# A change to a kernel

A Trainium2 kernel in raw Bass. Each change is traced through the code before it is run; then its result is given, and at the end why.

## The inputs

From the reference program:

~~~python
kernel_name = 'mk_seq_preln_d4_jaxref_r8_2dfd1f'
~~~

The reference program's inputs, by name, type and shape:

~~~text
L0_attn_x: float32 [4, 1024, 128]
L0_attn_Wq: float32 [128, 128]
L0_attn_Wk: float32 [128, 128]
L0_attn_Wv: float32 [128, 128]
L0_attn_Wb: float32 [128, 8]
L0_attn_ln_w: float32 [128]
L0_attn_ln_b: float32 [128]
L0_ffn_W1: float32 [128, 512]
L0_ffn_b1: float32 [512]
L0_ffn_quantum_phases: float32 [512]
L0_ffn_quantum_weights_real: float32 [512]
L0_ffn_quantum_weights_imag: float32 [512]
L0_ffn_W2: float32 [512, 128]
L0_ffn_b2: float32 [128]
L1_attn_W_Q: float32 [128, 128]
L1_attn_W_KV: float32 [128, 256]
L1_attn_W1: float32 [128, 128]
L1_attn_b1: float32 [128]
L1_attn_W2: float32 [128, 128]
L1_attn_b2: float32 [128]
L1_ffn_gate_w: float32 [128, 8]
L1_ffn_gate_b: float32 [8]
L1_ffn_expert_w: float32 [8, 128, 128]
L1_ffn_expert_b: float32 [8, 128]
L2_attn_Wq: float32 [128, 128]
L2_attn_bq: float32 [128]
L2_attn_Wk: float32 [128, 128]
L2_attn_bk: float32 [128]
L2_attn_Wv: float32 [128, 1024]
L2_attn_bv: float32 [1024]
L2_attn_gamma: float32 [128]
L2_attn_beta: float32 [128]
L2_ffn_W_r: float32 [128, 128]
L2_ffn_W_k: float32 [128, 128]
L2_ffn_W_v: float32 [128, 128]
L2_ffn_mu_r: float32 [128]
L2_ffn_mu_k: float32 [128]
L3_attn_q_w: float32 [128, 128]
L3_attn_k_w: float32 [128, 128]
L3_attn_v_w: float32 [128, 128]
L3_attn_out_w: float32 [128, 128]
L3_attn_out_b: float32 [128]
L3_ffn_w_gate: float32 [8, 128]
L3_ffn_w1: float32 [8, 128, 64]
L3_ffn_w2: float32 [8, 64, 128]
L3_ffn_w3: float32 [8, 128, 64]
L3_ffn_sw1: float32 [128, 128]
L3_ffn_sw2: float32 [128, 128]
L3_ffn_sw3: float32 [128, 128]
L3_ffn_expert_bias: float32 [8]
~~~

## The kernel

This version passes the check below. Parts that the changes do not touch are left out, as marked.

~~~python
from contextlib import ExitStack
from math import log, pi
import numpy as np
import concourse.bass as bass
from concourse import mybir
LAYERS = (0, 1, 2, 3, 4, 5, 6, 7)
F32 = mybir.dt.float32
BF16 = mybir.dt.bfloat16
F16 = mybir.dt.float16
I32 = mybir.dt.int32
ALU = mybir.AluOpType
ACT = mybir.ActivationFunctionType
AXX = mybir.AxisListType.X
P = 128
B, S, D = 4, 1024, 128
NT = B * S // P
GROUP = 4
GT = GROUP * P
# ... lines 19 to 21 left out
class Chain:
    def __init__(self, eng, sem):
        self.eng, self.sem, self.n = eng, sem, 0
    def do(self, ins):
        ins.then_inc(self.sem, 1)
        self.n += 1
    def sync(self):
        self.eng.wait_ge(self.sem, self.n)
# ... lines 30 to 32 left out
    def restart(self):
        if self.n:
            self.sync()
            self.eng.sem_clear(self.sem)
        self.n = 0
class Core:
    def __init__(self, nc, ctx, dram):
        self.nc, self.ctx, self.dram = nc, ctx, dram
        self.layer_sems = None
        self.sem_ctx = None
        self.programs = {e: [] for e in ("sync", "tensor", "scalar", "vector", "gpsimd")}
        self.X = self.sb("X", [P, NT, D])
        self.XT = self.sb("XT", [P, B * S])
        self.ident = self.sb("ident", [P, P])
        self.ident16 = self.sb("ident16", [P, P], BF16)
        self.mhalf = self.sb("mhalf", [P, P])
        self.ones_row = self.sb("ones_row", [1, P])
        self.psum = ctx.enter_context(nc.psum_tensor("psum", [P, 8, 512], F32))
        self.consts_in = self.sem("consts_in")
        self.ident16_in = self.sem("ident16_in")
        self.held = self.sem("held")
        self.layer_done = self.sem("layer_done")
        self.layers = 0
        self.free = []
        self.stats = self.sb("row_stats", [P, NT, 6])
        self.mv = self.sb("row_mv", [P, NT, 2])
        self.var = self.sb("row_var", [P, NT])
        self.rstd = self.sb("row_rstd", [P, NT])
        self.varied = self.sem("varied")
        self.rooted = self.sem("rooted")
        self.pieces = 0
        self.opening = None
        self.early = None
# ... lines 66 to 80 left out
    def plain(self, eng):
        eng.sem_inc(self.held, 1)
# ... lines 83 to 87 left out
class Early:
    def __init__(self, k, tag, pieces):
        self.k, self.pieces, self.first = k, pieces, k.pieces
        self.own, self.n = k.sem(f"{tag}_early_own"), 0
        k.pieces += len(pieces)
        k.early = self
    def place(self, x, j):
        first, step, count = self.pieces[j]
        return x[:, first:first + step * (count - 1) + 1:step]
    def tiles(self, j):
        first, step, count = self.pieces[j]
# ... lines 99 to 122 left out
def layer_norm(k, tag, twice=False, affine=None, affine_in=None, place=None, second_vector=None):
# ... lines 124 to 203 left out
    def scalar(a):
# ... lines 205 to 207 left out
        def normalise(g):
# ... lines 209 to 212 left out
            nc.scalar.activation(xn[z][:, MINE, :], k.X[:, t, :], ACT.Identity, scale=rstd[:, t:t + 1],
                                 bias=shift[:, t:t + 1]).then_inc(ready_a[z], 1)
        normalise(0)
        for g in range(NG):
# ... lines 217 to 220 left out
            dst = k.XT[:, g * GT:(g + 1) * GT]
# ... lines 222 to 233 left out
    k.add(vector=vector, tensor=tensor, scalar=scalar, gpsimd=gpsimd)
# ... lines 235 to 242 left out
    last = count // 2 - 1
# ... lines 244 to 246 left out
def sine_ffn(k):
    nc, d, ctx = k.nc, k.dram, k.layer_ctx
    FF = d["L0_ffn_W1"].shape[1]
    NF = FF // P
    w1 = k.sb("sf_w1", [P, FF], ctx=ctx)
    w2 = k.sb("sf_w2", [P, NF, D], ctx=ctx)
    cols = k.sb("sf_cols", [P, 4, NF], ctx=ctx)
# ... lines 254 to 269 left out
    xt = layer_norm(k, "sf")
# ... lines 271 to 408 left out
    k.add(vector=vector, scalar=scalar, tensor=tensor, gpsimd=gpsimd)
def delta_net(k):
    nc, d, ctx = k.nc, k.dram, k.layer_ctx
    H = d["L0_attn_Wb"].shape[1]
    HD = D // H
    C = P // B
    HC = C // 2
    NCH = S // C
    Q = 4
# ... lines 418 to 428 left out
    R = k.sb("dn_R", [P, NCH, 2, D], ctx=ctx)
# ... lines 430 to 435 left out
    def take(*shape):
        size = int(np.prod(shape))
        at = arena[:, place[0]:place[0] + size]
        place[0] += size
        names = "abcde"[:len(shape)]
        return at.rearrange(f"p ({' '.join(names)}) -> p {' '.join(names)}", **{n: s for n, s in zip(names, shape)}) if len(shape) > 1 else at
# ... lines 442 to 453 left out
    X = [take(2, D) for _ in range(3)]
# ... lines 455 to 464 left out
    om = nc.dram_tensor("dn_om", (B, S, D), F32, kind="Internal").ap()
    kst = nc.dram_tensor("dn_kst", (NB, 2, NC8, B, C, HP * HC), F32, kind="Internal").ap()
    pst = nc.dram_tensor("dn_pst", (NCH, B, C, 2, HP * C), F32, kind="Internal").ap()
    tst = nc.dram_tensor("dn_tst", (NCH, B, C, 2, HP * C), F32, kind="Internal").ap()
# ... lines 469 to 484 left out
    ws_in, v_in, s_in, state_in, low_v, vs_in, o_out = map(sem, ("ws_in", "v_in", "s_in", "state_in", "low_v", "vs_in", "o_out"))
# ... lines 486 to 488 left out
    xt = layer_norm(k, "dn", place=lambda i, g: XTc[:, g * (NCH // 2):(g + 1) * (NCH // 2), bass.ds(i, 1), :].rearrange("p c o t -> p c (o t)"))
    early = Early(k, "dn", [(m, M, B) for m in range(M)])
    bank = lambda n: k.psum[:, n, :]
# ... lines 492 to 495 left out
        for dst, src in ((wqkv, "dn_wqkv"), (lnw, "dn_lnw"), (lnb, "dn_lnb"), (consts, "dn_consts")):
            s.dma_start(dst[:, :], d[src]).then_inc(w_in, 16)
    k.first_loads(loads)
    def sync(s):
        def store_t(g):
            s.wait_ge(tx_in, 2 * (g + 1))
            for z in range(2):
                dst = tst[g * NC8:(g + 1) * NC8, :, :, z, :].rearrange("c b (y t) e -> (c b y) t e", y=2)
                s.dma_start(dst, T32[z * (P // 2):(z + 1) * (P // 2), :, :, :].rearrange("p t h s -> p t (h s)")).then_inc(t_stored[g], 16)
        def load(m):
            s.wait_ge(t_stored[m // 2], 32)
            s.wait_ge(p_stored[m % 2], stores(m))
            if m >= 2:
                s.wait_ge(xa_out, Q * (m - 1))
                s.wait_ge(pv_done, Q * (m - 1))
            s.dma_start(macro(Tt[m % 2]), of_macro(tst, m)).then_inc(t_loaded[m % 2], 16)
            s.dma_start(macro(Pm[m % 2]), of_macro(pst, m)).then_inc(p_loaded[m % 2], 16)
        for m in range(M):
# ... lines 514 to 519 left out
            for b2, z, part in rows:
                dst = kst[g, z, at, b2::2, :, :].rearrange("q a t e -> t q a e")
                s.dma_start(dst, KKst[m % 2][part, :, :, :].rearrange("p (q a) h t -> p q a (h t)", q=Q)).then_inc(k_stored[m % 2], 16)
            s.wait_ge(p_in, 2 * (m + 1))
            for b2, z, part in rows:
                dst = pst[m * Q:(m + 1) * Q, b2::2, :, z, :].rearrange("q a t e -> t q a e")
# ... lines 526 to 535 left out
        for m in range(M):
# ... lines 537 to 541 left out
            for b in range(B):
                dst = om[b, m * P:(m + 1) * P, :].rearrange("(q t) e -> t q e", q=Q)
# ... lines 544 to 687 left out
    def scalar(a):
# ... lines 689 to 715 left out
        def gram_low(m):
# ... lines 717 to 719 left out
            for y in range(2):
                src = k.psum[:, 4 + 2 * y:6 + 2 * y, :].rearrange("p g (a e x) -> p g a e x", e=2, x=C)[:, :, :, 1, 0:HC]
                dst = KKst[m % 2][:, :, 2 * y:2 * y + 2, :].rearrange("p a g t -> p g a t")
# ... lines 723 to 774 left out
        c_ = Chain(p, p_own)
# ... lines 776 to 831 left out
    def vector(v):
        c_ = Chain(v, own)
# ... lines 834 to 851 left out
        def gram_out(m):
            if m >= 2:
                v.wait_ge(p_stored[m % 2], stores(m - 2))
            for y in range(2):
                v.wait_ge(kk_low, 2 * m + y + 1)
                src = k.psum[:, 4 + 2 * y:6 + 2 * y, :].rearrange("p g (a e x) -> p g a e x", e=2, x=C)
                for g in range(2):
                    dst = KKst[m % 2][:, :, 2 * y + g, :]
                    nc.vector.scalar_tensor_tensor(dst, src[:, g, :, 1, HC:C], upper_half[:, 1:2], dst, ALU.mult, ALU.add).then_inc(kk_in, 1)
                dst = Pst[m % 2][:, :, 2 * y:2 * y + 2, :].rearrange("p a g t -> p g a t")
# ... lines 862 to 977 left out
    k.add(sync=sync, vector=vector, scalar=scalar, tensor=tensor, gpsimd=gpsimd)
def channel_mix(k):
# ... lines 980 to 983 left out
    part = [k.sb(f"cm_part{q}", [P, GT], ctx=ctx) for q in range(2)]
# ... lines 985 to 996 left out
    xt = layer_norm(k, "cm")
# ... lines 998 to 1001 left out
        for dst, src in ((wr, "cm_wr"), (wk, "cm_wk"), (wv, "cm_wv"), (mu, "cm_mu")):
# ... lines 1003 to 1079 left out
    k.add(vector=vector, scalar=scalar, tensor=tensor, gpsimd=gpsimd)
def dense_experts(k):
# ... lines 1082 to 1106 left out
    xt = layer_norm(k, "de")
# ... lines 1108 to 1111 left out
        for dst, src in ((gw, "L1_ffn_gate_w"), (gb, "de_gb"), (ew, "de_ew"), (eb, "L1_ffn_expert_b")):
# ... lines 1113 to 1120 left out
    def gpsimd(p):
# ... lines 1122 to 1124 left out
        with p.Fori(0, NG // 2) as i:
            for g in range(2):
# ... lines 1127 to 1129 left out
                nc.gpsimd.tensor_copy(stage[g][:, :], k.XT[:, bass.ds(i * 2 * GT + g * GT, GT)]).then_inc(staged2[g], 1)
        for g in range(NG):
            early.roots(p, g)
    def tensor(t):
# ... lines 1134 to 1145 left out
        def bias(n, i, g):
# ... lines 1147 to 1165 left out
        def body(n, i, g, more=True):
# ... lines 1167 to 1172 left out
    def scalar(a):
        with a.Fori(0, NG // 2) as i:
            for g in range(2):
                a.wait_ge(xt[g], i + 2)
                a.wait_ge(gated[g], i + 1)
                k.plain(a)
                nc.scalar.copy(stage[g][:, :], k.XT[:, bass.ds(i * 2 * GT + g * GT, GT)]).then_inc(staged[g], 1)
# ... lines 1180 to 1185 left out
    def vector(v):
        c = Chain(v, own)
        v.wait_ge(w_in, 64)
        with v.Fori(0, NG // 2) as i:
            for g in range(2):
                v.wait_ge(gated[g], i + 2)
                nc.vector.tensor_tensor(lg[:, bass.ds(i * 2 * GROUP + g * GROUP, GROUP), :],
                                        k.psum[:, g, 0:GROUP * E].rearrange("p (n e) -> p n e", e=E),
                                        gb[:, :].unsqueeze(1).to_broadcast([P, GROUP, E]), ALU.add).then_inc(taken[g], 1)
# ... lines 1195 to 1198 left out
        nc.vector.tensor_tensor(lg[:, :, :], lg[:, :, :], wide(m), ALU.subtract).then_inc(centred, 1)
# ... lines 1200 to 1208 left out
        v.sem_inc(weighed, 1)
        c.restart()
        def add_bias(n, i, g):
# ... lines 1212 to 1215 left out
            v.sem_inc(biased[g], 1)
        def add_experts(n, i, g, more=True):
            for pair in range(GROUP // 2):
                for h in range(HALVES):
# ... lines 1220 to 1232 left out
                    v.sem_inc(summed[h], 1)
            v.sem_inc(wst_free[g], 1)
# ... lines 1235 to 1241 left out
    k.add(vector=vector, scalar=scalar, tensor=tensor, gpsimd=gpsimd)
def test_time_mlp(k):
# ... lines 1244 to 1248 left out
    NCH = S // T
    SWEEPS = 3
    R = 3 * P
# ... lines 1252 to 1257 left out
    earlier = k.sb("tt_earlier", [P, P], ctx=ctx)
# ... lines 1259 to 1272 left out
    bank = lambda n: k.psum[:, n, :]
# ... lines 1274 to 1276 left out
    xt = layer_norm(k, "tt")
    early = Early(k, "tt", [(g * GROUP, 1, GROUP) for g in range(NG)])
    xt_v = k.XT[:, :].rearrange("p (b c t) -> p b c t", b=B, c=NCH)
    def loads(s):
        if layer:
            s.wait_ge(k.layer_done, layer)
        for dst, src in ((wkv, "L1_attn_W_KV"), (wq, "tt_wq"), (w0, "tt_w0"), (earlier, "tt_earlier"), (ones, "tt_ones")):
            s.dma_start(dst[:, :], d[src]).then_inc(w_in, 16)
    k.first_loads(loads)
    class Run:
        def __init__(self, tag, sweeps):
            names = ("staged", "kv_psum", "kv_in", "gram", "gm_in", "h", "sig", "a", "gate", "p", "pm", "y", "dy", "q", "qm",
                     "da", "dh", "turned", "rows", "grads1", "grads2", "weights1", "weights2", "own", "p_own")
            self.sweeps = sweeps
            (self.staged, self.kv_psum, self.kv_in, self.gram, self.gm_in, self.h, self.sig, self.a, self.gate, self.p,
             self.pm, self.y, self.dy, self.q, self.qm, self.da, self.dh, self.turned, self.rows, self.grads1, self.grads2, self.weights1, self.weights2,
             self.own, self.p_own) = (k.sem(f"tt{tag}_{n}") for n in names)
# ... lines 1294 to 1300 left out
        def each(self, eng, c, sweep):
            N = self.sweeps
# ... lines 1303 to 1366 left out
        def scalar(self, a):
            def take_kv(c, g):
                a.wait_ge(self.kv_psum, c + 1)
                nc.scalar.copy(kv[g][:, :], bank(PREP)[:, 0:R]).then_inc(self.kv_in, 1)
            def body(c, g, more):
                def sweep(n, m, s):
                    a.wait_ge(self.h, n + 1)
                    nc.scalar.activation(sg[:, :], bank(HB)[:, 0:P], ACT.Sigmoid, bias=b1).then_inc(self.sig, 1)
# ... lines 1375 to 1380 left out
                    nc.scalar.mul(r[:, 2 * P:R], bank(TB)[:, 0:P], -ETA).then_inc(self.rows, 1)
                self.each(a, c, sweep)
            self.chunks(a, lambda: take_kv(0, 0), body)
        def gpsimd(self, p):
            c_ = Chain(p, self.p_own)
            def put_stage(c, g):
                k.plain(p)
                nc.gpsimd.tensor_copy(stage[g][:, :, :], xt_v[:, :, bass.ds(c, 1), :]).then_inc(self.staged, 1)
            def body(c, g, more):
                def sweep(n, m, s):
# ... lines 1391 to 1399 left out
                    p.sem_inc(self.gate, 1)
                self.each(p, c, sweep)
            self.chunks(p, lambda: put_stage(0, 0), body)
        def vector(self, v):
# ... lines 1404 to 1408 left out
            def body(c, g, more):
                def sweep(n, m, s):
# ... lines 1411 to 1418 left out
                    nc.vector.scalar_tensor_tensor(dyT[:, :], bank(YB)[:, 0:P], b2, kv[g][:, P:2 * P], ALU.add, ALU.subtract).then_inc(self.dy, 1)
# ... lines 1420 to 1439 left out
    class Lagged:
        def __init__(self):
            names = ("staged", "kv_psum", "kv_in", "gram", "gm_in", "h", "sig", "a", "t_own", "p", "pm", "y", "dy", "q", "qm", "da", "dh",
                     "turned_a", "turned_dy", "rows_a", "rows_dy", "grads1", "grads2", "weights1", "weights2", "p_own")
            (self.staged, self.kv_psum, self.kv_in, self.gram, self.gm_in, self.h, self.sig, self.a, self.t_own, self.p, self.pm, self.y,
             self.dy, self.q, self.qm, self.da, self.dh, self.turned_a, self.turned_dy, self.rows_a, self.rows_dy, self.grads1, self.grads2,
             self.weights1, self.weights2, self.p_own) = (k.sem(f"ttf_{n}") for n in names)
            self.table = k.sem("ttf_table")
            self.sp, self.judged = k.free_sem("ttf_sp"), k.free_sem("ttf_judged")
# ... lines 1449 to 1515 left out
        def scalar(self, a):
            nc.scalar.activation(sgq[0][0:1, 0:1], k.mhalf[0:1, 0:1], ACT.Sigmoid).then_inc(self.table, 1)
            a.wait_ge(self.table, 1)
            def take_kv(c, g):
                a.wait_ge(self.kv_psum, c + 1)
                nc.scalar.copy(kv[g][:, :], bank(PREP)[:, 0:R]).then_inc(self.kv_in, 1)
            def body(c, g, more):
                for s in range(SWEEPS):
# ... lines 1524 to 1526 left out
                    nc.scalar.activation(sg[:, :], bank(HB)[:, 0:P], ACT.Sigmoid, bias=b1).then_inc(self.sig, 1)
# ... lines 1528 to 1537 left out
        def gpsimd(self, p):
            c_ = Chain(p, self.p_own)
            def put_stage(c, g):
                k.plain(p)
                nc.gpsimd.tensor_copy(stage[g][:, :, :], xt_v[:, :, bass.ds(c, 1), :]).then_inc(self.staged, 1)
            def body(c, g, more):
# ... lines 1544 to 1552 left out
                p.sem_inc(self.judged, 1)
# ... lines 1554 to 1562 left out
            p.sem_inc(self.judged, 1)
        def vector(self, v):
# ... lines 1565 to 1568 left out
            def body(c, g, more):
                for s in range(SWEEPS):
# ... lines 1571 to 1577 left out
                    nc.vector.tensor_tensor(sp[:, :], sg[:, :], tsp[:, :], ALU.subtract).then_inc(self.sp, 1)
# ... lines 1579 to 1581 left out
                    nc.vector.scalar_tensor_tensor(dyT[:, :], bank(YB)[:, 0:P], b2, kv[g][:, P:2 * P], ALU.add, ALU.subtract).then_inc(self.dy, 1)
# ... lines 1583 to 1613 left out
    def vector_judge(v):
# ... lines 1615 to 1621 left out
        v.sem_inc(summed, 1)
# ... lines 1623 to 1638 left out
    def vector(v):
        vector_judge(v)
        v.sem_inc(settle, 1)
# ... lines 1642 to 1666 left out
    def tensor(t):
# ... lines 1668 to 1676 left out
        def hidden(g):
# ... lines 1678 to 1680 left out
            nc.tensor.matmul(bank(2 + z), wq1[:, :], k.XT[:, g * GT:(g + 1) * GT], start=True, stop=True).then_inc(hq[z], 1)
# ... lines 1682 to 1696 left out
    def scalar(a):
# ... lines 1698 to 1702 left out
        for g in range(NG):
# ... lines 1704 to 1707 left out
            nc.scalar.activation(sgq[z][:, :], bank(2 + z), ACT.Sigmoid, bias=b1).then_inc(sq[z], 1)
    def gpsimd(p):
        for g in range(2):
            p.wait_ge(xt[g], NG // 2 + 1)
        nc.gpsimd.memset(dsum[:, :], 0.0).then_inc(zeroed, 1)
        nc.gpsimd.memset(vsum[:, :], 0.0).then_inc(zeroed, 1)
        p.wait_ge(zeroed, 2)
        fast.gpsimd(p)
        branch(p, exact.gpsimd)
        for g in range(NG):
# ... lines 1718 to 1725 stand in the diff
        return self.i * per + (self.c // 3) * per + add
    def at(self, ahead):
        return Head(self.i, self.c + ahead)
def attention(k, tag, H, HD, blocked):
    nc, d, ctx = k.nc, k.dram, k.layer_ctx
    BLOCK = 64
    N = B * H
    V1 = HD + 1
    NTB = S // P
    HALF = S // 2
    NBL = S // BLOCK
    LEAD = 13 if blocked else 12
    RT = 32
    KR = 6 * HD
    copies = (0, 64) if KR <= 64 else (0,)
# ... lines 1741 to 1746 stand in the diff
    last_heads = 2 + (N - 4) % 3
    rounds = (N - first_heads - last_heads) // 3
    w = {n: k.sb(f"{tag}_w{n}", [P, D], ctx=ctx) for n in "qkv"}
    bias = k.sb(f"{tag}_bias", [P, 2], ctx=ctx) if not blocked else None
    gamma_beta = k.sb(f"{tag}_gamma_beta", [P, 2], ctx=ctx) if not blocked else None
    bv_row = k.sb(f"{tag}_bv_row", [1, D], ctx=ctx) if not blocked else None
    parts = {n: [k.sb(f"{tag}_p{n}{g}", [P, 3, GT], BF16, ctx=ctx) for g in range(2)] for n in "qk"}
    rest = {n: [k.sb(f"{tag}_r{n}{g}", [P, GT], ctx=ctx) for g in range(2)] for n in "qk"}
    vall = k.sb(f"{tag}_vall", [P, N, NTB, V1], ctx=ctx)
    vh = [k.sb(f"{tag}_vh{g}", [P, NTB, RT], ctx=ctx) for g in range(3)]
    qs = [k.sb(f"{tag}_qs{g}", [P, S], BF16, ctx=ctx) for g in range(3)]
    ks = [k.sb(f"{tag}_ks{g}", [P, S], BF16, ctx=ctx) for g in range(3)]
    QU = S // 4
# ... lines 1760 to 1770 left out
    corr = [k.sb(f"{tag}_corr{g}", [P, NTB], ctx=ctx) for g in range(3)]
    den = k.sb(f"{tag}_den", [P, NTB], ctx=ctx)
    recip = k.sb(f"{tag}_recip", [P, NTB], ctx=ctx) if not blocked else None
    recips = [k.sb(f"{tag}_recip{g}", [P, NTB], ctx=ctx) for g in range(3)] if blocked else None
    onorm = [k.sb(f"{tag}_onorm{g}", [P, NTB, HD], ctx=ctx) for g in range(3)]
# ... lines 1776 to 1781 stand in the diff
    projected, v_in, stored = many("projected", 2), many("v_in", 2, True), many("stored", 2, True)
    upper_in, rest_in, middle_in, split = many("upper_in", 2), many("rest_in", 2, True), many("middle_in", 2), many("split", 2)
    loaded, m_in = many("loaded", 3), many("m_in", 3, True)
    a_own = mk("a_own")
    if blocked:
        key_loaded, prev_in, den_in, recip_in = many("key_loaded", 3), mk("prev_in"), mk("den_in"), mk("recip_in")
    else:
        bias_out, bias_in = mk("bias_out"), mk("bias_in")
    rows_in, rows_free = many("rows_in", 2), many("rows_free", 2, True)
# ... lines 1791 to 1797 left out
    if not blocked:
        wv_full = k.sb(f"{tag}_wv_full", [P, D, 8], ctx=ctx)
        bv_full = k.sb(f"{tag}_bv_full", [1, D, 8], ctx=ctx)
        bv_all = k.sb(f"{tag}_bv_all", [P, D], ctx=ctx)
    n_w = 4 if blocked else 6
    def clear(a, piece):
        c_ = Chain(a, a_own)
# ... lines 1805 to 1816 left out
        a.sem_inc(cleared, 1)
    def weights(v):
        c_ = Chain(v, own)
# ... lines 1820 to 1825 left out
        v.sem_inc(ready, 1)
    if blocked:
        xt = layer_norm(k, tag, second_vector=weights)
        O = k.XT
    else:
        aff_in = k.sem(f"{tag}_aff_in")
        xt = layer_norm(k, tag, twice=True, affine=(gamma_beta[:, 0:1], gamma_beta[:, 1:2]), affine_in=(aff_in, 16),
                        second_vector=weights)
        early = Early(k, tag, [(0, 1, N // 2), (N // 2, 1, N // 2 - 2), (N - 2, 1, 2)])
    def heads(eng, body, fewer=0):
        for c in range(first_heads):
            body(Head(0, c), c)
        with eng.Fori(0, rounds - fewer) as i:
            for c in range(first_heads, first_heads + 3):
                body(Head(i, c), None)
        for c in range(N - last_heads - 3 * fewer, N):
            body(Head(0, c), c)
# ... lines 1843 to 1845 left out
    def loads(s):
# ... lines 1847 to 1851 left out
        else:
            s.dma_start(gamma_beta[:, :], d[f"{tag}_gamma_beta"]).then_inc(aff_in, 16)
            for n in "qk":
                s.dma_start(w[n][:, :], d[f"{tag}_w{n}"]).then_inc(w_in, 16)
            s.dma_start(bias[:, :], d[f"{tag}_bias"]).then_inc(w_in, 16)
            s.dma_start(wv_full[:, :, :], d["L2_attn_Wv"].rearrange("p (c u) -> p c u", u=8)).then_inc(w_in, 16)
            s.dma_start(bv_full[:, :, :], d["L2_attn_bv"].rearrange("(o c u) -> o c u", o=1, u=8)).then_inc(w_in, 16)
# ... lines 1859 to 1875 stand in the diff
                row = at
                for parts_ in windows[t_]:
                    src = stk[t_][bass.ds(n.of(1), 1), 0:parts_ * HD, :].rearrange("n r s -> (n r) s")
                    s.dma_start(dst[b][row:row + parts_ * HD, :], src).then_inc(landed[b], 16)
                    row += parts_ * HD
        def maxima(n):
            b = n.c % 3
            s.wait_ge(mparts_in, n.of(1, 2))
            k.plain(s)
            for z in range(3):
                s.dma_start(qs[b][MR + z:MR + z + 1, :], mparts[b][:, z, :]).then_inc(m_in[b], 16)
        def body(n, c):
            if c is None or c < N - 2:
                if not (c is not None and c == 0):
                    for h in range(2):
                        s.wait_ge(st_in[h], n.of(8))
                    k.plain(s)
                load(n.at(2), K0, key_loaded if blocked else loaded)
            if blocked and (c is None or c < N - 3):
                for z in range(2):
                    s.wait_ge(rows_in[z], n.of(4, 4))
                k.plain(s)
# ... lines 1898 to 1938 stand in the diff
        def key_scores(n, x_, h):
            b = n.c % 3
            slot, wait = ring(n, 2 * x_ + h)
            if wait:
                t.wait_ge(*wait)
                k.plain(t)
            nc.tensor.matmul(bank(4 + slot), ks[b][K0:P, x_ * P:(x_ + 1) * P], qs[b][K0:P, h * HALF:(h + 1) * HALF],
                             start=True, stop=True).then_inc(st_in[h], 1)
        def values(n, step):
            for x_ in value_tiles.get(step, ()):
# ... lines 1949 to 1952 left out
                k.plain(t)
                for j in range(4):
                    last = nc.tensor.matmul(k.psum[j * RT:(j + 1) * RT, VB, 0:QU], vh[n.c % 3][:, x_, :], pt[x_][:, j, :],
                                            start=x_ == 0, stop=x_ == NTB - 1, skip_group_check=True)
                last.then_inc(pv, 1)
        def turn_out(n, start):
# ... lines 1959 to 1961 left out
            for m in range(2):
                last = nc.tensor.matmul(out[:, m, :, :], oT[n.c % 3][:, m, :], sel[:, :, :],
                                        start=start and m == 0, stop=True, skip_group_check=True)
            last.then_inc(turned, 1)
        def body(n, c):
            for x_ in range(NTB):
                lead = n.at((x_ + LEAD) // NTB)
                r = (x_ + LEAD) % NTB
                ahead = c is None or lead.c < N
                if ahead and r == 0:
                    t.wait_ge(loaded[lead.c % 3], lead.third(96, 96))
                if x_ == 0:
                    t.wait_ge(m_in[n.c % 3], n.third(48, 49))
                    if blocked:
                        t.wait_ge(key_loaded[n.c % 3], n.third(96, 96))
# ... lines 1977 to 1979 left out
                    key_scores(n, x_, h)
                if x_ == 5 and c != 0:
                    t.wait_ge(out_read, n.of(1))
                values(n, x_)
                if c != 0:
# ... lines 1985 to 1996 stand in the diff
        turn_out(Head(0, N - 1), True)
    def scalar(a):
        for i in range(B):
            for g in range(2):
                a.wait_ge(projected[g], i + 1)
                a.wait_ge(stored[g], i * 96 + 1)
                for z, n in enumerate("qk"):
                    if blocked:
                        nc.scalar.copy(parts[n][g][:, 0, :], bank(2 + 3 * g + z)).then_inc(upper_in[g], 1)
                    else:
                        nc.scalar.activation(parts[n][g][:, 0, :], bank(2 + 3 * g + z), ACT.Identity, bias=bias[:, z:z + 1]).then_inc(upper_in[g], 1)
                a.wait_ge(rest_in[g], i + 2)
                for n in "qk":
                    nc.scalar.copy(parts[n][g][:, 1, :], rest[n][g][:, :]).then_inc(middle_in[g], 1)
                if 2 * i + g < 4:
                    clear(a, 2 * i + g)
        def take_out(n):
            a.wait_ge(pv, n.of(8, 8))
            k.plain(a)
# ... lines 2016 to 2022 left out
        def body(n, c):
            for x_ in range(NTB):
                for h in range(2):
                    slot, _ = ring(n, 2 * x_ + h)
# ... lines 2027 to 2029 left out
                    nc.scalar.activation(pt[x_][:, :, h * P:(h + 1) * P].rearrange("p j (a m) -> p j a m", m=2),
                                         bank(4 + slot).rearrange("p (a j m) -> p j a m", j=4, m=2), ACT.Exp, scale=SCALE).then_inc(pt_in, 1)
# ... lines 2032 to 2042 left out
            nc.scalar.activation(corr[g][:, :], dcorr[g][:, :], ACT.Exp, scale=SCALE).then_inc(corr_in, 1)
        if blocked:
            correction(Head(0, 0))
        heads(a, body)
        take_out(Head(0, N - 1))
        take_turned(Head(0, N - 1))
# ... lines 2049 to 2056 stand in the diff
                p.wait_ge(neg_in, n.of(1, 2))
            else:
                for z in range(2):
                    p.wait_ge(rows_free[z], n.of(4, 5))
            if n.c >= 3:
                p.wait_ge(m_in[g], n.third(48, 1))
            k.plain(p)
            c_.step(nc.gpsimd.tensor_copy(mparts[g][:, 0, :], negmax[g][:, :]))
            c_.step(nc.gpsimd.tensor_tensor(mrest[:, :], negmax[g][:, :], mparts[g][:, 0, :], ALU.subtract))
            c_.step(nc.gpsimd.tensor_copy(mparts[g][:, 1, :], mrest[:, :]))
            c_.step(nc.gpsimd.tensor_tensor(mparts[g][:, 2, :], mrest[:, :], mparts[g][:, 1, :], ALU.subtract))
            p.sem_inc(mparts_in, 1)
            if blocked:
# ... lines 2070 to 2072 left out
                k.plain(p)
                c_.step(nc.gpsimd.tensor_tensor(dcorr[g][:, :], negmax[g][:, :], prev[g][:, :], ALU.subtract))
                p.sem_inc(dcorr_in, 1)
            c_.restart()
        def stage_v(n):
# ... lines 2078 to 2080 left out
            nc.gpsimd.tensor_copy(vh[n.c % 3][:, :, 0:V1], vall[:, bass.ds(n.of(1), 1), :, :].rearrange("p o n e -> p (o n) e")).then_inc(
# ... lines 2082 to 2089 left out
        def divisor(n):
# ... lines 2091 to 2095 left out
            k.plain(p)
            c_.step(nc.gpsimd.tensor_scalar(den[:, :], corr[g][:, :], 1.0, None, ALU.add))
            c_.step(nc.gpsimd.tensor_tensor(den[:, :], den[:, :], oS[g][:, :, HD], ALU.mult))
            c_.restart()
            p.sem_inc(den_in, 1)
        def divide(n):
            g = n.c % 3
            p.wait_ge(recip_in, n.of(1, 1))
            k.plain(p)
            dst = O[:, :].rearrange("p (r c) -> p r c", r=NTB)[:, :, bass.ds(n.of(HD), HD)]
            nc.gpsimd.tensor_tensor(dst, oS[g][:, :, 0:HD], recips[g][:, :].unsqueeze(2).to_broadcast([P, NTB, HD]), ALU.mult).then_inc(normed, 1)
        def body(n, c):
            if blocked and (c is None or c > 1):
                divide(n.at(-2))
            if c is None or c < N - 1:
                split_max(n.at(1))
                stage_v(n.at(1))
            if blocked and c != 0:
                divisor(n.at(-1))
# ... lines 2115 to 2120 stand in the diff
            divide(Head(0, N - 2))
            divisor(Head(0, N - 1))
            divide(Head(0, N - 1))
            p.wait_ge(normed, N)
            p.sem_inc(all_done, 1)
        if not blocked:
            early.roots(p, 0)
            early.roots(p, 1)
        add(Head(0, N - 1))
        if not blocked:
            p.wait_ge(added, N + 1)
            p.sem_inc(k.layer_done, 1)
            early.roots(p, 2)
    def vector(v):
        c_ = Chain(v, own)
        if not blocked:
            v.wait_ge(bias_out, 1)
# ... lines 2138 to 2170 stand in the diff
            if r == 0 and n.c >= 3:
                if blocked:
                    v.wait_ge(neg_in, n.of(1, -1))
# ... lines 2174 to 2180 stand in the diff
                ins = nc.vector.tensor_reduce(negmax[g][:, r:r + 1], src, AXX, ALU.max, negate=True)
            ins.then_inc(rows_free[slot], 1)
        def negative(n):
            g = n.c % 3
            for z in range(2):
                v.wait_ge(rows_free[z], n.of(4, 5))
            if n.c >= 3:
                v.wait_ge(dcorr_in, n.of(1, -2))
            k.plain(v)
            nc.vector.tensor_reduce(negmax[g][:, :], blockmax[g][:, :, :], AXX, ALU.min).then_inc(neg_in, 1)
            nc.vector.tensor_reduce(prev[g][:, :], blockmax[g][:, :, 0:NBL - 1], AXX, ALU.min).then_inc(prev_in, 1)
        def denominator(n):
            v.wait_ge(out_read, n.of(1, 1))
            if n.c >= 3:
                v.wait_ge(added, n.of(1, -1))
                k.plain(v)
# ... lines 2197 to 2205 left out
        def finish(n):
            g = n.c % 3
            dst = onorm[g][:, :, :]
            c_.sync()
            c_.step(nc.vector.tensor_tensor(dst, oS[g][:, :, 0:HD], recip[:, :].unsqueeze(2).to_broadcast([P, NTB, HD]), ALU.mult))
            c_.restart()
            v.sem_inc(normed, 1)
        def body(n, c):
            for x_ in range(NTB):
# ... lines 2215 to 2218 left out
                lead = n.at((x_ + LEAD) // NTB)
                if c is None or lead.c < N:
                    row_max(lead, (x_ + LEAD) % NTB)
                if x_ == (NTB - 1 - LEAD) % NTB and blocked and (c is None or c < N - 1):
                    negative(n.at(1))
                if c != 0:
                    if x_ == 5 and not blocked:
                        denominator(n.at(-1))
                    if x_ == (7 if blocked else 5):
# ... lines 2228 to 2237 stand in the diff
        inverse(Head(0, N - 1))
        if not blocked:
            finish(Head(0, N - 1))
            v.wait_ge(added, N + 1)
            early.whole(v, 2)
    k.add(sync=sync, vector=vector, scalar=scalar, tensor=tensor, gpsimd=gpsimd)
    if blocked:
        project_out(k, tag, O, H, HD, all_done, 1, xt)
def project_out(k, tag, O, H, HD, head_done, N, xt):
    nc, d, ctx = k.nc, k.dram, k.layer_ctx
    NTB = S // P
# ... lines 2249 to 2251 left out
    oT = [k.sb(f"{tag}_ooT{z}", [P, S], ctx=ctx) for z in range(2)]
# ... lines 2253 to 2256 left out
    def sync(s):
        s.dma_start(ow[:, :], d[f"{tag}_ow"]).then_inc(w_in, 16)
        s.dma_start(ob[:, :], d[f"{tag}_ob"]).then_inc(w_in, 16)
# ... lines 2260 to 2285 left out
    def scalar(a):
        for b in range(B):
            for g in range(2):
# ... lines 2289 to 2292 left out
                dst = oT[b % 2][:, :].rearrange("d (p r) -> d r p", r=NTB)[:, g * GROUP:(g + 1) * GROUP, :]
                nc.scalar.copy(dst, k.psum[:, g, :].rearrange("d (m p) -> d m p", m=GROUP)).then_inc(taken[g], 1)
# ... lines 2295 to 2308 left out
    def gpsimd(p):
        p.wait_ge(w_in, 32)
        for g in range(2):
            p.wait_ge(xt[g], NG // 2 + 1)
        for n in range(NG):
            xs = k.X[:, n * GROUP:(n + 1) * GROUP, :]
            nc.gpsimd.tensor_tensor(xs, xs, ob[:, :].unsqueeze(1).to_broadcast([P, GROUP, D]), ALU.add).then_inc(biased, 1)
        for g in range(NG):
            early.roots(p, g)
    k.add(sync=sync, vector=vector, scalar=scalar, tensor=tensor, gpsimd=gpsimd)
def routed_ffn(k):
    nc, d, ctx = k.nc, k.dram, k.layer_ctx
    E, _, HID = d["L3_ffn_w1"].shape
# ... lines 2322 to 2375 left out
    xt = layer_norm(k, "rf")
    bank = lambda n: k.psum[:, n, :]
    def loads(s):
        if layer:
            s.wait_ge(k.layer_done, layer)
        for dst, src in ((sw1, "rf_sw1"), (sw2, "rf_sw2"), (sw3, "rf_sw3"), (gw, "rf_gw"), (eb, "rf_eb"), (consts, "rf_consts")):
            s.dma_start(dst[:, :], d[src]).then_inc(w_in, 16)
# ... lines 2383 to 2388 left out
    def tensor(t):
# ... lines 2390 to 2431 left out
        for g in range(2):
            t.wait_ge(xt[g], NG // 2 + 1)
# ... lines 2434 to 2463 left out
        t.sem_inc(folded, 1)
# ... lines 2465 to 2498 left out
    def vector(v):
# ... lines 2500 to 2539 left out
        v.wait_ge(xt[0], 2)
        V.tensor_tensor(xg[:, :, :, :].rearrange("p g q e -> p (g q) e"), k.XT[:, 0:E].unsqueeze(1).to_broadcast([P, E * K * E, E]),
                        delta.unsqueeze(2).to_broadcast([P, E * K * E, E]), ALU.mult).then_inc(xg_in, 1)
# ... lines 2543 to 2546 left out
        V.tensor_tensor(lg[:, :, :], logits, wide(m[:, :]), ALU.subtract).then_inc(centred, 1)
# ... lines 2548 to 2604 left out
        v.sem_inc(table_in, 1)
# ... lines 2606 to 2633 left out
    k.add(vector=vector, scalar=scalar, tensor=tensor, gpsimd=gpsimd)
BUILDERS = {7: routed_ffn, 4: lambda k: attention(k, "sa", 8, 16, False), 6: lambda k: attention(k, "ba", 16, 8, True),
            2: test_time_mlp, 3: dense_experts, 5: channel_mix, 0: delta_net, 1: sine_ffn}
def build(nc, dram, out):
    with ExitStack() as ctx:
        k = Core(nc, ctx, dram)
        stored = k.sem("stored")
# ... lines 2641 to 2643 left out
        k.add(gpsimd=halves)
        def load(s):
            s.dma_start(k.mhalf[:, :], dram["mhalf"]).then_inc(k.consts_in, 16)
            s.dma_start(k.X[:, :, :], dram["L0_attn_x"].rearrange("b (t p) d -> p (b t) d", p=P)).then_inc(k.consts_in, 16)
            s.dma_start(k.ident[:, :], dram["ident"]).then_inc(k.consts_in, 16)
            s.dma_start(k.ones_row[:, :], dram["ones_row"]).then_inc(k.consts_in, 16)
        k.add(sync=load)
# ... lines 2651 to 2653 left out
        def turn_over(s, n):
# ... lines 2655 to 2660 left out
            for m in (n + 1,) if n else (0, 1):
                if m < len(kept):
                    for f in kept[m][1]:
                        s.sem_inc(f, 1)
                    s.sem_inc(opened, 1)
        for n, which in enumerate(LAYERS):
# ... lines 2667 to 2682 left out
            for e in k.programs:
                k.programs[e].append(lambda eng, e=e: eng.sem_inc(arrived[e], 1))
        n_layers = k.layers
        def store(s):
            s.wait_ge(k.layer_done, n_layers)
            s.dma_start(out.rearrange("b (t p) d -> p (b t) d", p=P), k.X[:, :, :]).then_inc(stored, 16)
            s.wait_ge(stored, 16)
        k.add(sync=store)
# ... lines 2691 to 2711 left out
def lay_out(inputs):
# ... lines 2713 to 2724 left out
    C, HD = P // B, D // a["L0_attn_Wb"].shape[1]
    r, x = (np.arange(P) % C)[:, None], np.arange(C)[None, :]
    p, col, two = np.arange(P)[:, None], np.arange(P)[None, :], np.arange(2)[None, :]
    parts = [x >= r, p // HD == col // HD, p // HD % 2 == two, p % C // (C // 2) == two, p % 2 == two]
# ... lines 2729 to 2737 left out
    step = np.arange(P) % (P // B)
# ... lines 2739 to 2760 left out
    before = lambda n: np.tile((np.arange(n)[None, :] < np.arange(n)[:, None]).astype(f).reshape(-1), (P, 1))
# ... lines 2762 to 2768 left out
def kernel(**inputs):
# ... lines 2770 to 2773 left out
    dram = {n: nc.dram_tensor(f"in_{n}", v.shape, mybir.dt.from_np(v.dtype), kind="ExternalInput").ap()
# ... lines 2775 to 2779 left out
~~~

## The check

Each version is built for the chip and then run in the instruction-level simulator with its race detector on. The run must end, and the outputs must be finite and agree with the reference within bounds. A version can fail by a data race, a semaphore race, a deadlock, NaN or inf, wrong values, a read of memory that it has not written, or a refusal by the build. The simulator fills memory that was never written with NaN and refuses most reads of bytes that still belong to an earlier tile. The race detector takes semaphore waits and drains, with what follows from them, as order. Queue order serves between TensorE's matmuls and transposes, except in the row-tile case below; on another engine it does not order a compute instruction's write after an earlier compute instruction's read, whatever the distance. It also counts as data races, when nothing orders them, two engines on one PSUM bank and 32-partition quadrant, reads included; two matmuls from different row tiles of one tiling mode into one bank and quadrant; and two Pool instructions in which different Q7 cores both read or both write the same 16 partitions, the cores being counted from each operand's start partition. A wait on an engine's compute instruction covers its earlier compute instructions. Most reads of SBUF or PSUM bytes last written under another tensor's name are refused, padding included.

## Change 1, to the kernel above

~~~diff
--- before.py
+++ after.py
@@ -1718,8 +1718,8 @@
             early.roots(p, g)
     k.add(vector=vector, scalar=scalar, tensor=tensor, gpsimd=gpsimd)
 class Head:
-    def __init__(self, i, c):
-        self.i, self.c = i, c
+    def __init__(self, i, c, ramp=False):
+        self.i, self.c, self.ramp = i, c, ramp
     def of(self, per, add=0, by=1):
         return self.i * (per * 3 // by) + (per * self.c + add) // by
     def third(self, per, add):
@@ -1741,6 +1741,8 @@
     KP = 64 if KR <= 64 else KR
     K0 = copies[-1]
     MR = K0 + KR
+    EARLY = {3: (0, 1), 4: (2, 3), 5: (4, 5), 6: (6, 7), 7: (8, 9)}
+    N_EARLY = 10
     windows = {"q": (3, 1, 2), "k": (2, 3, 1)}
     SCALE = float(HD) ** -0.5
     first_heads = 2
@@ -1776,6 +1778,8 @@
     stk = {n: nc.dram_tensor(f"{tag}_{n}stk", (N, 3 * HD, S), BF16, kind="Internal").ap() for n in "qk"}
     bank = lambda n: k.psum[:, n, :]
     VB = 7
+    def row_bank(n, r):
+        return 0 if n.ramp and n.c * NTB + r < N_EARLY else 2 * (r % 2)
     mk = lambda n: k.sem(f"{tag}_{n}")
     many = lambda n, count, free=False: [(k.free_sem if free else k.sem)(f"{tag}_{n}{g}") for g in range(count)]
     w_in, ready, cleared, own, p_own = map(mk, ("w_in", "ready", "cleared", "own", "p_own"))
@@ -1859,17 +1863,6 @@
         s.dma_start(sel[:, :, :], d[f"{tag}_sel"]).then_inc(w_in, 16)
     k.first_loads(loads)
     def sync(s):
-        with s.Fori(0, B) as i:
-            for g in range(2):
-                s.wait_ge(split[g], i + 1)
-                k.plain(s)
-                for n in "qk":
-                    for part in range(3):
-                        dst = stk[n][bass.ds(i * H, H), part * HD:(part + 1) * HD, g * GT:(g + 1) * GT]
-                        s.dma_start(dst, parts[n][g][:, part, :]).then_inc(stored[g], 16)
-        for g in range(2):
-            s.wait_ge(stored[g], B * 6 * 16 + 1)
-        s.wait_ge(cleared, 4)
         def load(n, at, landed):
             b = n.c % 3
             for t_, dst in (("q", qs), ("k", ks)):
@@ -1898,41 +1891,50 @@
                 load(n.at(3), 0, loaded)
             if c is None or c < N - 1:
                 maxima(n.at(1))
-        load(Head(0, 0), 0, loaded)
-        load(Head(0, 1), 0, loaded)
+        def store(i, g):
+            s.wait_ge(split[g], i + 1)
+            for n in "qk":
+                for part in range(3):
+                    dst = stk[n][i * H:(i + 1) * H, part * HD:(part + 1) * HD, g * GT:(g + 1) * GT]
+                    s.dma_start(dst, parts[n][g][:, part, :]).then_inc(stored[g], 16)
+        def first_load(c, at, landed):
+            s.wait_ge(cleared, c + 1)
+            load(Head(0, c), at, landed)
+        store(0, 0)
+        store(0, 1)
+        for g in range(2):
+            s.wait_ge(stored[g], 6 * 16 + 1)
+            k.plain(s)
+        first_load(0, 0, loaded)
+        store(1, 0)
+        first_load(1, 0, loaded)
+        store(1, 1)
         if blocked:
-            load(Head(0, 2), 0, loaded)
-            load(Head(0, 0), K0, key_loaded)
-            load(Head(0, 1), K0, key_loaded)
+            first_load(0, K0, key_loaded)
+        store(2, 0)
+        if blocked:
+            first_load(1, K0, key_loaded)
+        store(2, 1)
+        if blocked:
+            first_load(2, 0, loaded)
+        store(3, 0)
+        store(3, 1)
         maxima(Head(0, 0))
+        s.wait_ge(cleared, 4)
+        for g in range(2):
+            s.wait_ge(stored[g], B * 6 * 16 + 1)
+            k.plain(s)
         heads(s, body, fewer=1 if blocked else 0)
     def tensor(t):
         t.wait_ge(ready, 1)
         if not blocked:
             nc.tensor.matmul(bank(7)[:, 0:P], k.ones_row[:, :], bv_row[:, :], start=True, stop=True).then_inc(bias_out, 1)
-        for i in range(B):
-            for g in range(2):
-                t.wait_ge(xt[g], i + 2)
-                t.wait_ge(rest_in[g], i + 1)
-                t.wait_ge(v_in[g], i + 1)
-                if not blocked and i == 0 and g == 1:
-                    t.wait_ge(bias_in, 1)
-                cols = k.XT[:, i * S + g * GT:i * S + (g + 1) * GT]
-                for z, n in enumerate("qk"):
-                    nc.tensor.matmul(bank(2 + 3 * g + z), w[n][:, :], cols, start=True, stop=True)
-                for m in range(GROUP):
-                    last = nc.tensor.matmul(bank(4 + 3 * g)[:, m * P:(m + 1) * P], k.XT[:, i * S + g * GT + m * P:i * S + g * GT + (m + 1) * P], w["v"][:, :],
-                                            start=m == 0, stop=True, skip_group_check=True)
-                last.then_inc(projected[g], 1)
-        for g in range(2):
-            t.wait_ge(rest_in[g], B + 1)
-            t.wait_ge(v_in[g], B + 1)
         def rows_scores(n, r, h):
             b, slot = n.c % 3, r % 2
             if h == 0:
                 t.wait_ge(rows_free[slot], n.of(4, r // 2 + 1))
                 k.plain(t)
-            last = nc.tensor.matmul(bank(2 * slot + h), qs[b][0:KP, :].rearrange("p (a r) -> p r a", r=NTB)[:, r, :],
+            last = nc.tensor.matmul(bank(row_bank(n, r) + h), qs[b][0:KP, :].rearrange("p (a r) -> p r a", r=NTB)[:, r, :],
                                     ks[b][0:KP, h * HALF:(h + 1) * HALF], start=True, stop=True)
             if h == 1:
                 last.then_inc(rows_in[slot], 1)
@@ -1985,12 +1987,39 @@
                     values(n.at(-1), x_ + NTB)
                 if x_ == 4 and c != 0:
                     turn_out(n.at(-1), False)
-        for R in range(LEAD):
-            n = Head(0, R // NTB)
+        def ramp(R):
+            n = Head(0, R // NTB, True)
             if R % NTB == 0:
                 t.wait_ge(loaded[n.c], 96)
+            if 0 < R < N_EARLY:
+                t.wait_ge(rows_free[(R - 1) % 2], (R - 1) // 2 + 2)
             for h in range(2):
                 rows_scores(n, R % NTB, h)
+        def project(i, g):
+            t.wait_ge(xt[g], i + 2)
+            t.wait_ge(rest_in[g], i + 1)
+            t.wait_ge(v_in[g], i + 1)
+            if not blocked and i == 0 and g == 1:
+                t.wait_ge(bias_in, 1)
+            cols = k.XT[:, i * S + g * GT:i * S + (g + 1) * GT]
+            for z, n in enumerate("qk"):
+                nc.tensor.matmul(bank(2 + 3 * g + z), w[n][:, :], cols, start=True, stop=True)
+            for m in range(GROUP):
+                last = nc.tensor.matmul(bank(4 + 3 * g)[:, m * P:(m + 1) * P], k.XT[:, i * S + g * GT + m * P:i * S + g * GT + (m + 1) * P], w["v"][:, :],
+                                        start=m == 0, stop=True, skip_group_check=True)
+            last.then_inc(projected[g], 1)
+        for step in range(2 * B):
+            project(step // 2, step % 2)
+            for R in EARLY.get(step, ()):
+                if R == 0:
+                    for g in range(2):
+                        t.wait_ge(xt[g], B + 1)
+                ramp(R)
+        for g in range(2):
+            t.wait_ge(rest_in[g], B + 1)
+            t.wait_ge(v_in[g], B + 1)
+        for R in range(N_EARLY, LEAD):
+            ramp(R)
         heads(t, body)
         for step in range(NTB, 2 * NTB):
             values(Head(0, N - 1), step)
@@ -2049,8 +2078,6 @@
     def gpsimd(p):
         c_ = Chain(p, p_own)
         p.wait_ge(cleared, 4)
-        for g in range(2):
-            p.wait_ge(v_in[g], B + 1)
         def split_max(n):
             g = n.c % 3
             if blocked:
@@ -2115,6 +2142,8 @@
             if c != 0:
                 add(n.at(-1))
         split_max(Head(0, 0))
+        for g in range(2):
+            p.wait_ge(v_in[g], B + 1)
         stage_v(Head(0, 0))
         heads(p, body)
         if blocked:
@@ -2138,33 +2167,6 @@
             c_.step(nc.vector.tensor_copy(bv_all[:, :], bank(7)[:, 0:P]))
             c_.restart()
             v.sem_inc(bias_in, 1)
-        with v.Fori(0, B) as i:
-            for g in range(2):
-                v.wait_ge(projected[g], i + 1)
-                k.plain(v)
-                src = bank(4 + 3 * g).rearrange("p (m h e) -> p h m e", m=GROUP, h=H)
-                dst = vall[:, bass.ds(i * H, H), g * GROUP:(g + 1) * GROUP, 0:HD]
-                if blocked:
-                    nc.vector.tensor_copy(dst, src).then_inc(v_in[g], 1)
-                else:
-                    more = bv_all[:, :].rearrange("p (h e) -> p h e", h=H).unsqueeze(2).to_broadcast([P, H, GROUP, HD])
-                    nc.vector.tensor_tensor(dst, src, more, ALU.add).then_inc(v_in[g], 1)
-                v.wait_ge(upper_in[g], i * 2 + 2)
-                k.plain(v)
-                for z, n in enumerate("qk"):
-                    if blocked:
-                        c_.do(nc.vector.tensor_tensor(rest[n][g][:, :], bank(2 + 3 * g + z), parts[n][g][:, 0, :], ALU.subtract))
-                    else:
-                        c_.do(nc.vector.scalar_tensor_tensor(rest[n][g][:, :], bank(2 + 3 * g + z), bias[:, z:z + 1], parts[n][g][:, 0, :],
-                                                             ALU.add, ALU.subtract))
-                c_.sync()
-                v.sem_inc(rest_in[g], 1)
-                v.wait_ge(middle_in[g], i * 2 + 2)
-                k.plain(v)
-                for n in "qk":
-                    c_.do(nc.vector.tensor_tensor(parts[n][g][:, 2, :], rest[n][g][:, :], parts[n][g][:, 1, :], ALU.subtract))
-                c_.restart()
-                v.sem_inc(split[g], 1)
         def row_max(n, r):
             slot, g = r % 2, n.c % 3
             v.wait_ge(rows_in[slot], n.of(4, r // 2 + 1))
@@ -2174,7 +2176,7 @@
                 else:
                     v.wait_ge(mparts_in, n.of(1, -1))
                 k.plain(v)
-            src = k.psum[:, 2 * slot:2 * slot + 2, :].rearrange("p b s -> p (b s)")
+            src = k.psum[:, row_bank(n, r):row_bank(n, r) + 2, :].rearrange("p b s -> p (b s)")
             if blocked:
                 ins = nc.vector.tensor_reduce(blockmax[g][:, r, :], src.rearrange("p (n s) -> p n s", s=BLOCK), AXX, ALU.max, negate=True)
             else:
@@ -2228,10 +2230,41 @@
                         inverse(n.at(-1))
                     if x_ == 6 and not blocked:
                         finish(n.at(-1))
-        for R in range(LEAD):
-            row_max(Head(0, R // NTB), R % NTB)
+        def ramp(R):
+            row_max(Head(0, R // NTB, True), R % NTB)
             if R == NTB and blocked:
                 negative(Head(0, 0))
+        def take(i, g, between):
+            v.wait_ge(projected[g], i + 1)
+            src = bank(4 + 3 * g).rearrange("p (m h e) -> p h m e", m=GROUP, h=H)
+            dst = vall[:, i * H:(i + 1) * H, g * GROUP:(g + 1) * GROUP, 0:HD]
+            if blocked:
+                nc.vector.tensor_copy(dst, src).then_inc(v_in[g], 1)
+            else:
+                more = bv_all[:, :].rearrange("p (h e) -> p h e", h=H).unsqueeze(2).to_broadcast([P, H, GROUP, HD])
+                nc.vector.tensor_tensor(dst, src, more, ALU.add).then_inc(v_in[g], 1)
+            for R in between[0:1]:
+                ramp(R)
+            v.wait_ge(upper_in[g], i * 2 + 2)
+            for z, n in enumerate("qk"):
+                if blocked:
+                    c_.do(nc.vector.tensor_tensor(rest[n][g][:, :], bank(2 + 3 * g + z), parts[n][g][:, 0, :], ALU.subtract))
+                else:
+                    c_.do(nc.vector.scalar_tensor_tensor(rest[n][g][:, :], bank(2 + 3 * g + z), bias[:, z:z + 1], parts[n][g][:, 0, :],
+                                                         ALU.add, ALU.subtract))
+            c_.sync()
+            v.sem_inc(rest_in[g], 1)
+            for R in between[1:2]:
+                ramp(R)
+            v.wait_ge(middle_in[g], i * 2 + 2)
+            for n in "qk":
+                c_.do(nc.vector.tensor_tensor(parts[n][g][:, 2, :], rest[n][g][:, :], parts[n][g][:, 1, :], ALU.subtract))
+            c_.restart()
+            v.sem_inc(split[g], 1)
+        for step in range(2 * B):
+            take(step // 2, step % 2, EARLY.get(step, ()))
+        for R in range(N_EARLY, LEAD):
+            ramp(R)
         heads(v, body)
         if not blocked:
             denominator(Head(0, N - 1))
~~~

### Trace

1. The diff in order.
- `Head` gains `ramp`; `at` does not pass it on.
- `EARLY`, `N_EARLY = 10` and `row_bank` select banks 0-1 for ramp rows below 10, otherwise `2 * (r % 2)`.
- sync: the `Fori` of stores becomes static `store(i, g)` calls with first loads interleaved (`split`, `stored`, `cleared`, `loaded`, `key_loaded`; stk in DRAM, qs, ks).
- tensor: projections (banks 2-7) move into `project`, ramp rows run between them, and `ramp` gains a wait on `rows_free`.
- gpsimd: the `v_in` waits move after `split_max(Head(0, 0))`.
- vector: the `Fori` becomes static `take`, with ramp rows in its gaps; `row_max` reads through `row_bank`.

2. Sync and DRAM. Can head 0 load before its rows are stored? `store` issues 6 DMAs of 16 each, and `stored[g]` is made by `many("stored", 2, True)`, so it starts at 1. The wait `6 * 16 + 1` = 97 therefore means batch 0 has fully landed for that g, and `store(1, g)` is issued only later. Heads 0, 1 and 2 all lie in batch 0 (H is 8 or 16). The Trainium skill's DMA page says that only the full count means the data has landed and that two DMAs sharing a semaphore can mislead. Here no batch 1 store is in flight at the 97 wait. The scalar wait for 193 before batch 2 likewise precedes `split[g]` 3, which gates `store(2, g)`. The counts do not mix.

3. Clears against loads. `first_load(c, ...)` waits for `cleared` c + 1. Scalar calls `clear(a, 2 * i + g)` in steps 0 to 3, ending in `a.sem_inc(cleared, 1)`. Which buffer each piece clears is in lines left out, so the verdict cannot rest on it. Gpsimd still waits for 4.

4. Is there a cycle? At step 3 tensor issues `project(1, 1)`, then row 0 waits for `xt[g]` 5 and `loaded[0]` 96. That load needs `split` 1 and `cleared` 1, both from batch 0. Vector in `take(1, 1, (0, 1))` takes v, then blocks on row 0, which tensor issues without needing vector. Row 1 waits for `rows_free[0]` >= 0 + 2 = 2, which is row 0's increment on the initial 1. Step 4 needs `rest_in[0]` 3 and `v_in[0]` 3, given by vector's step 2. Scalar there wants `stored[0]` 193, from `store(1, 0)`, which needs only `split[0]` 2. At row 8, `loaded[1]` comes from `first_load(1, 0, loaded)`, issued earlier. No cycle shows.

5. The end of sync. `maxima(Head(0, 0))` waits for `mparts_in`, from `split_max(Head(0, 0))`. Unblocked, that needs `rows_free[z]` 5, meaning rows 0-7, all taken by step 6. Blocked, it needs `negative`, called at R == 8 in step 7. All stores are already issued when sync reaches `maxima`, and the moved `v_in` waits guard only `stage_v`. This closes.

6. Early rows and projection banks. Projections use 2, 3, 4 for g = 0 and 5, 6, 7 for g = 1; early rows use 0, 1. The two sets are disjoint. The `xt[g]` >= 5 waits put the whole layer norm before row 0. Within the early rows one bank pair is shared by both slots, so row R must wait for the read of row R-1:
- R = 1: `rows_free[0]` >= 2, row 0 read.
- R = 5: `rows_free[0]` >= 4//2 + 2 = 4, rows 0, 2, 4 read.
- R = 9: `rows_free[0]` >= 8//2 + 2 = 6, rows 0, 2, 4, 6, 8 read.
Each is exact, and the two halves of a row are TensorE instructions in queue order.

7. Handing over at R = 10. `for R in range(N_EARLY, LEAD)` begins with `Head(0, 1, True)`, r = 2. `row_bank` tests 1 * 8 + 2 = 10 < 10, false, and returns 2 * (2 % 2) = 0. So row 10 writes banks 0 and 1, exactly where row 9 lies (9 < 10 gives 0). What makes row 10 wait for the read of row 9? `if 0 < R < N_EARLY` is false for 10. `rows_scores` has slot 0 and waits for `rows_free[0]` >= `n.of(4, 2)` = 4 + 2 = 6, which is row 8's read. Row 9's read increments `rows_free[1]`, and that is not waited on.

8. Could the waits placed between, `rest_in[g]` and `v_in[g]` at B + 1 = 5, cover it? Vector's step 7 is `take(3, 1, (8, 9))`. It issues the v copy (`v_in[1]` to 5), `ramp(8)`, the two rest instructions, `c_.sync()`, `v.sem_inc(rest_in[1], 1)` (reaching 5), and only then `for R in between[1:2]: ramp(R)` with R = 9. Both semaphores reach 5 before the reduce of row 9 starts. `rest_in[0]` and `v_in[0]` are older still. These waits cover vector's earlier instructions, not this later one.

9. The schedule at that place. Tensor issues row 9 after `rows_free[0]` reaches 6, then needs `rest_in[1]` 5, then issues row 10 into bank 0. Vector waits for `rows_in[1]`, raised by row 9's second matmul, then reads banks 0 and 1 with `tensor_reduce`. Nothing orders this read before row 10's matmuls. Once `rest_in[1]` is posted, row 10 can follow row 9, while the reduce reads 1024 columns. The Trainium skill's PSUM page says a TensorE write and a VectorE read on one bank and quadrant at once raise `PSUM_COLLISION`, and that the hardware does not arbitrate. All four quadrants are shared here.

10. Remaining rows. R = 11 has slot 1, bank 2, and waits for `rows_free[1]` >= 4 + 2 = 6, which is row 9's read; the earlier bank 2-3 readers are covered by `rest_in` 5. R = 12 has slot 0 and waits for `rows_free[0]` 7, row 10's read. So only the step from 9 to 10 is open. It occurs in both attention layers, since LEAD is 12 or 13.

11. Weighing. Store counts, load order and gpsimd order close on the printed lines; the clear pieces stay unseen. The open pair is row 10's matmuls against row 9's reduce in banks 0 and 1, and it is missing on every schedule because no semaphore path exists. Row 9's maxima could also become wrong, but the race detector meets the unordered pair first. The forecast is a data race.

Verdict before the run: it fails with a data race (chance of passing: 4 in 100).

### Result

The version failed with a data race.

~~~text
PsumBankConflict: PSUM bank conflict (core 0): PE WRITE(psum) and the earlier DVE READ(psum) both use PSUM bank 0, partitions 0-31, and nothing orders them: the earlier instruction is DVE instruction #2204 and engine PE is only synchronized with DVE instructions through #2203.
Prior Instruction I-15659 : DVE TensorReduce wait:S[sa_rows_in1]>=5 out=[dt.float32@sa_negmax1_set+1:[[8, 128], [1, 1]]] in=[dt.float32@psum_set:[[4096, 128], [1, 1024]]] op=AluOpType.max axis=AxisListType.X negate=True  update:S[sa_rows_free1]++1
Current Instruction I-6621 :  PE Matmult out=[dt.float32@psum_set:[[4096, 128], [1, 512]]] in=[dt.bfloat16@sa_ks1_set:[[1024, 96], [1, 512]], dt.bfloat16@sa_qs1_set+2:[[1024, 96], [8, 128]]] start_tensor_calc=True stop_tensor_calc=True tile_size=(128, 128) tile_position=(0, 0) 
~~~

## Trying a fix

Step 7 of the trace found this fault. `S[sa_rows_in1]>=5` marks the reduce of row 9, DVE #2204, reading bank 0; the matmul from `sa_qs1` at offset 2 is row 10. PE is synchronized only through #2203, because `if 0 < R < N_EARLY` leaves 10 out.

~~~diff
--- before.py
+++ after.py
@@ -1992,5 +1992,5 @@
             if R % NTB == 0:
                 t.wait_ge(loaded[n.c], 96)
-            if 0 < R < N_EARLY:
+            if 0 < R <= N_EARLY:
                 t.wait_ge(rows_free[(R - 1) % 2], (R - 1) // 2 + 2)
             for h in range(2):
~~~

At R = 10 tensor now waits for `rows_free[1]` >= 9 // 2 + 2 = 6: the initial 1 plus the reads of rows 1, 3, 5, 7 and 9. That read needs only row 9's matmuls, issued before the wait, so no cycle arises. Row 11's increment follows the wait. Rows 11 and 12 already have their waits. The risk left is a fault that this one hid, in the main loop or in the blocked layer. Chance of passing: 86 in 100.

The patched version passed the check.

The run confirms that the patch cures the fault in the simulator; the patched version was not run on a chip. It keeps the change whole and gives up only the unsafe overlap of row 10 with row 9's read. The same wait could stand before `for R in range(N_EARLY, LEAD)`. The forecast's "needs only row 9's matmuls" is false: vector also passes `upper_in[1]` and `c_.sync()` first, yet without a cycle.

## Why change 1 failed

The deciding rule is in the check and in the Trainium skill's PSUM page: a TensorE write and a VectorE read of one bank and quadrant need an order between them, and a semaphore wait covers at most the instruction that raised it, that engine's earlier ones and what was already ordered before them. Before the change, `bank(2 * slot + h)` kept neighbouring rows in different bank pairs, so a wait on a row's own slot was enough. That page also says that a colliding reader mostly gets wrong data, so a chip is exposed whenever the two overlap (not run).

The trace in hindsight. The forecast of a data race was right. Step 7 decided it, and step 8 ruled out the other cover. The counts in steps 6 and 10 recount correctly. Step 4 says that `store(1, 0)` "needs only `split[0]` 2", which is false: sync first passes the waits for `stored[g]` 97 and, in `first_load(0, 0, loaded)`, for `cleared` 1. These come from batch 0, so there is still no cycle. Step 3 left the clear pieces open because their lines are left out. The patched version passes with only the comparison changed, which settles that doubt for this check and agrees with the conclusions of steps 2, 4 and 5 on store counts and deadlock. The trace named no second fault, and none showed.

To carry over. When a change gives ring slots a temporary shared buffer, such as a PSUM bank, check the first item after the temporary range: it can return to the buffer of the last temporary item while its ordinary slot wait covers a different reader.
